# A change to a kernel

A Trainium2 kernel in raw Bass. Each change is traced through the code before it is run; then its result is given, and at the end why.

## The inputs

From the reference program:

~~~python
kernel_name = 'mk_sandwich_d1_jaxref_r4_9d0476'
~~~

The reference program's inputs, by name, type and shape:

~~~text
L0_attn_x: float32 [4, 1024, 256]
L0_attn_W_dq: float32 [64, 256]
L0_attn_W_uq: float32 [256, 64]
L0_attn_W_dkv: float32 [64, 256]
L0_attn_W_uk: float32 [256, 64]
L0_attn_W_uv: float32 [256, 64]
L0_attn_W_o: float32 [256, 256]
L0_ffn_Wg: float32 [256, 8]
L0_ffn_gamma: float32 [8, 256]
L0_ffn_beta: float32 [8, 256]
L0_ffn_W1: float32 [8, 256, 1024]
L0_ffn_b1: float32 [8, 1024]
L0_ffn_W2: float32 [8, 1024, 256]
L0_ffn_b2: float32 [8, 256]
~~~

## The kernel

This version passes the check below. Parts that the changes do not touch are left out, as marked.

~~~python
# ... lines 1 to 5 stand in the diff
F32 = mybir.dt.float32
F32R = mybir.dt.float32r
BF16 = mybir.dt.bfloat16
ALU = mybir.AluOpType
ACT = mybir.ActivationFunctionType
AX = mybir.AxisListType
P = 128
B, T, C = 4, 1024, 256
N = B * T
NH, HS, KVL = 16, 16, 64
CT = C // P
CH = 512
NCH = T // CH
TC = CH // P
TB = T // P
GH = 4
NG = NH // GH
KR = 3 * HS
KM = KR + 2
VW = HS + 1
LN_EPS = 1e-5
SCRATCH = "Internal"
def settle(eng, passed):
    eng.sem_inc(passed, 1)
class Store:
    def __init__(self, nc, ctx, tag):
        self.nc, self.ctx, self.tag = nc, ctx, tag
    def sb(self, name, shape, dt=F32):
        return self.ctx.enter_context(self.nc.sbuf_tensor(f"{self.tag}_{name}", shape, dt))
    def ps(self, name, shape, dt=F32):
# ... lines 36 to 42 stand in the diff
def add_slot(slots, s, g):
    slots["q"].append(s.sb(f"q{g}", [P, 2, T], F32R))
    slots["k"].append(s.sb(f"k{g}", [P, GH, T], F32R))
# ... lines 46 to 62 stand in the diff
        for dst, src in ((qg[rows[0]], q_hi), (kg[rows[0], e::2], k_hi), (qg[rows[1]], q_hi), (kg[rows[1], e::2], k_lo),
                         (qg[rows[2]], q_lo), (kg[rows[2], e::2], k_hi)):
# ... lines 65 to 72 stand in the diff
    with ExitStack() as ctx:
        s = Store(nc, ctx, "proj")
        ident = keep["ident"]
        hi = s.sb("hi", [P, 2, 4, CH], F32R)
        lo = s.sb("lo", [P, 2, 4, CH], F32R)
        v = s.sb("v", [P, 2, TC, NH, VW])
# ... lines 79 to 115 left out
        with nc.Block() as block:
            @block.sync
            def _(sp):
                for dst, src in ((ident[:], d["ident"]),
# ... lines 120 to 127 left out
                    sp.dma_start(dst, src).then_inc(w_in, 16)
# ... lines 129 to 132 left out
                def store(b):
                    for u in range(2):
                        c = b * 2 + u
                        cols = slice(u * CH, (u + 1) * CH)
                        for m, name in ((0, "qs"), (2, "ks")):
                            dst = d[name][bass.ds(b, 1)].rearrange("o k (m p) t -> (o k) p m t", p=P)
                            sp.wait_ge(hi_done, c * 4 + m + 2)
                            sp.dma_start(dst[0, :, :, cols], hi[:, u, m:m + 2].bitcast(F32)).then_inc(stored[u], 16)
                            sp.wait_ge(lo_done, c * 4 + m + 2 + 4)
                            sp.dma_start(dst[1, :, :, cols], lo[:, u, m:m + 2].bitcast(F32)).then_inc(stored[u], 16)
                        sp.wait_ge(v_kept, c * 4 + 4 + 2)
                        vs = d["vs"][bass.ds(b, 1)].rearrange("o p k w -> (o p) (k w)")
                        part = TC * NH * VW
# ... lines 146 to 151 left out
            def _(pool):
# ... lines 153 to 155 left out
                def deviation(c, u):
                    pool.wait_ge(mv_done, c * TC + TC)
# ... lines 158 to 163 left out
                for n, (dst, value) in enumerate(((mhalf[:], -0.5), (kvw[0:KVL], 0.0), (wuqT[KVL:P], 0.0),
                                                  (v[:, :, :, :, HS:VW], 1.0),
                                                  (slots["q"][0][:].bitcast(F32), 0.0))):
                    pool.memset(dst, value).then_inc(consts, 1)
# ... lines 168 to 178 left out
            def _(dve):
                def moments(c, u, n):
# ... lines 181 to 184 left out
                    dve.wait_ge(stats_done, c * TC + TC)
# ... lines 186 to 196 left out
                dve.memset(slots["k"][0][:].bitcast(F32), 0.0).then_inc(slots["init"][0], 1)
                dve.nop().then_inc(lo_done, 4)
# ... lines 199 to 205 left out
                dve.tensor_copy(kvw[KVL:P], psQ[KVL:P, 0:2, 0:C]).then_inc(kv_kept, 1)
                def body(b):
                    for u in range(2):
                        c = b * 2 + u
                        if exists(c + 2):
                            moments(c + 2, u, b + 2)
                        dve.wait_ge(stored[u], b * PER + 1)
                        for m in range(4):
                            dve.wait_ge(hi_done, c * 4 + m + 1)
                            dve.tensor_tensor(lo[:, u, m], psQ[:, m], hi[:, u, m], ALU.subtract).then_inc(lo_done, 1)
                        if exists(c + 2):
                            normalise(c + 2, u)
# ... lines 218 to 221 left out
            def _(act):
                act.nop().then_inc(z_kept, 1)
                act.nop().then_inc(v_kept, 2)
                for u in range(2):
                    act.nop().then_inc(stored[u], 1)
# ... lines 227 to 231 left out
                def body(b):
                    for u in range(2):
                        c = b * 2 + u
                        act.wait_ge(z_made, c + 1)
                        act.activation(z[:, u], psZ[:], ACT.Copy).then_inc(z_kept, 1)
                        if exists(c + 1):
                            keep_xT(c + 1, 1 - u)
                        act.wait_ge(stored[u], b * PER + 1)
                        for m in range(4):
                            act.wait_ge(qk_made, c * 4 + m + 1)
                            act.activation(hi[:, u, m], psQ[:, m], ACT.Copy).then_inc(hi_done, 1)
                            if m % 2 == 1:
                                act.wait_ge(v_made, c * 2 + m // 2 + 1)
                                for t in range(m - 1, m + 1):
                                    act.activation(v[:, u, t, :, 0:HS], psV[:, t % 2].rearrange("p (h w) -> p h w", h=NH),
                                                   ACT.Copy).then_inc(v_kept, 1)
                with act.Fori(0, B - 1) as b:
                    body(b)
                act.wait_ge(rows_stored, 32)
                for u in range(2):
# ... lines 252 to 258 stand in the diff
                def turn(c, u):
                    pe.wait_ge(xn_done, c + 1)
                    if not (isinstance(c, int) and c == 0):
                        pe.wait_ge(xT_kept, c)
                    for t in range(TC):
# ... lines 264 to 274 left out
                pe.matmul(psQ[KVL:P, 0, 0:C], amat[:], wdq[:], start=True, stop=True).then_inc(kv_made, 1)
                turn(0, 0)
                pe.wait_ge(kv_kept, 1)
                def body(b):
                    for u in range(2):
                        c = b * 2 + u
                        pe.wait_ge(xT_kept, c + 1)
                        pe.wait_ge(z_kept, c + 1)
                        for k in range(CT):
                            ins = pe.matmul(psZ[:], wz[:, k], xnT[:, u, k], start=(k == 0), stop=(k == CT - 1))
                        ins.then_inc(z_made, 1)
                        if exists(c + 1):
                            turn(c + 1, 1 - u)
                        pe.wait_ge(z_kept, c + 2)
                        for m in range(4):
                            pe.wait_ge(lo_done, c * 4 + m + 1)
                            w = wuqT[:, m * P:(m + 1) * P] if m < 2 else kvw[:, 0, (m - 2) * P:(m - 1) * P]
                            pe.matmul(psQ[:, m], w, z[:, u], start=True, stop=True).then_inc(qk_made, 1)
                            if m % 2 == 1:
                                pe.wait_ge(v_kept, c * 4 + (m - 1) + 2)
                                for t in range(m - 1, m + 1):
                                    ins = pe.matmul(psV[:, t % 2], z[:, u, t * P:(t + 1) * P], kvw[:, 1], start=True, stop=True)
                                ins.then_inc(v_made, 1)
                with pe.Fori(0, B - 1) as b:
                    body(b)
                body(B - 1)
# ... lines 301 to 308 stand in the diff
        out.append((heads, pieces))
    for e in range(2):
        add((e, e + 2), ((0, 0, P, 0), (4, CH, P, 8)))
    for e in range(2):
        add((e, e + 2), ((1, 0, 2 * P, 1),))
    for i in range(2, TB):
# ... lines 315 to 319 left out
        if i > 5:
            for h in range(GH):
                add((h,), ((i, CH, (i - 3) * P, 4 + i),))
    return out
UNITS = max_units()
# ... lines 325 to 351 stand in the diff
        ident, identb, future = keep["ident"], keep["identb"], keep["future"]
        y = keep["y"]
        pt = s.sb("pt", [P, NPT, GH, CH])
        raw = s.sb("raw", [P, HALF_W])
        raw_hi = s.sb("raw_hi", [P, HALF_W], F32R)
        for g in range(1, NSL):
            add_slot(slots, s, g)
        qg, kg, vg, loaded = slots["q"], slots["k"], slots["v"], slots["loaded"]
        pm = s.sb("pm", [P, 2, 2, GH, 2 * TB])
        mt = s.sb("mt", [GH * 2 * TB, P], F32R)
        ot = s.sb("ot", [P, CH])
        sums = s.sb("sums", [P, 2, TC, GH, VW])
        rec = s.sb("rec", [P, 2, TC, GH])
        minus = s.sb("minus", [P, TC, GH])
        onesb = s.sb("onesb", [1, CH], BF16)
        ps_s = [s.ps(f"ps_s{i}", [P, 2, CH]) for i in range(2)]
        ps_m = [s.ps(f"ps_m{i}", [P, CH]) for i in range(NBK)]
        ps_o = s.ps("ps_o", [P, CH])
        m_in = [s.sem(f"m_in{g}") for g in range(NSL)]
        started, masked = s.sem("started"), s.sem("masked")
        st_made, ex_done, pv_done, ot_done, rec_done, y_done = (
            s.sem(n) for n in ("st_made", "ex_done", "pv_done", "ot_done", "rec_done", "y_done"))
        bank_made = [s.sem(f"bank_made{i}") for i in range(NBK)]
# ... lines 375 to 446 stand in the diff
                pool.memset(minus[:], -1.0).then_inc(started, 1)
                for g in range(1, NSL):
# ... lines 449 to 506 stand in the diff
                    if whole:
                        pe.matmul(out[:, 0:squares * P].rearrange("p (s k) -> p s k", k=P), identb[:],
                                  future[:, CH - P:CH].unsqueeze(1).to_broadcast([P, squares, P]), start=True, stop=False)
                    for n, (i, k0, keys, h) in enumerate(pieces_of):
                        diag = m not in MASKED and k0 + keys == (i + 1) * P and not whole
                        end = (n + 1) * keys
                        ins = pe.matmul(out[:, end - keys:end], qg[slot][:, h // 2, i * P:(i + 1) * P],
                                        kg[slot][:, h, k0:k0 + keys], start=not whole,
                                        stop=not diag and (not whole or n == squares - 1))
# ... lines 516 to 631 stand in the diff
                    place += TC * (place >= TC)
                    if m in MASKED:
                        return dve.tensor_tensor_reduce(src, src, future[:, CH - keys:CH], 1.0, LOWEST, ALU.add, ALU.max,
                                                        pm[:, g % 2, 0, h, place:place + 1])
                    if len(pieces) > 1:
                        return dve.tensor_reduce(pm[:, g % 2, 0, h:h + 3:2, 0:TB + TC + 1:TB + TC].rearrange("p h s -> p s h"),
                                                 src.rearrange("p (s h k) -> p s h k", h=2, k=keys), AX.X, ALU.max)
                    if len(heads) > 1:
# ... lines 640 to 681 stand in the diff
NT = K * N // XT + E
CAP = N + XT
MOE_EPS = 1e-6
ROW = C + 2
TILES = N // P
def route(nc, d, keep):
    with ExitStack() as ctx:
# ... lines 689 to 692 left out
        slot = s.sb("slot", [P, K, TILES], mybir.dt.uint32)
        gb = keep["gb"]
        w1, w2 = keep["w1_0"], keep["w2_0"]
# ... lines 696 to 708 left out
        before = s.sb("before", [P, P], BF16)
# ... lines 710 to 717 left out
        which = s.sb("which", [P, K, TB])
        pick = s.sb("pick", [P, K, TB, E])
        taken = s.sb("taken", [P, TB, E], BF16)
        part = s.sb("part", [P, E])
# ... lines 722 to 749 left out
        stat, aggr, rs, step = s.sem("stat"), s.sem("aggr"), s.sem("rs"), s.sem("step")
# ... lines 751 to 764 left out
        with nc.Block() as block:
            @block.sync
            def _(sp):
                for dst, src in ((wg[:], d["wg"].rearrange("(k p) e -> p k e", p=P)), (before[:], d["before"]),
                                 (ei[:], d["ei"]), (ti[:], d["ti"]), (gam[:, 0], d["gamma"]), (gam[:, 1], d["beta"]),
                                 (etile[:], d["etile"]), (home[:], d["home"])):
                    sp.dma_start(dst, src).then_inc(c_in, 16)
# ... lines 772 to 789 left out
            def _(pool):
# ... lines 791 to 824 left out
            def _(dve):
                dve.wait_ge(consts, 3)
                def moments(n, src, call):
                    settle(dve, keep["passed"])
                    for t in range(TB):
                        dve.bn_stats(stats[:, n, t], src(t)).then_inc(stat, 1)
# ... lines 831 to 849 left out
                def pick_experts(b):
                    n = 0
                    def then(ins):
                        nonlocal n
                        n += 1
                        ins.then_inc(step, 1)
                        dve.wait_ge(step, b * STEPS_B + (n + START))
# ... lines 857 to 873 left out
                    dve.nop().then_inc(picked, 1)
# ... lines 875 to 880 left out
                    dve.tensor_copy(slot[:, :, bass.ds(b * TB, TB)], slot_f[:]).then_inc(slots_in, 1)
# ... lines 882 to 884 left out
                    dve.nop().then_inc(counting, 1)
# ... lines 886 to 889 left out
                def body(b):
                    moments(0, lambda t: head_tile(b + 1, t), b * 3 + 2)
                    if not isinstance(b, int):
                        pick_experts(b - 1)
                    normalise(b, b * 3 + 1)
                    moments(2, lambda t: xb[:, t], b * 3 + 3)
                    residual(b + 1)
                    moments(1, lambda t: head_tile(b + 1, t), b * 3 + 4)
                body(0)
                dve.wait_ge(c_in, 16 * 8)
                dve.tensor_copy(xh[:, :, C], home[:, 0:TILES]).then_inc(homes, 1)
                dve.wait_ge(consts, 4)
                dve.tensor_copy(zeros[:, :, C], home[:, TILES:]).then_inc(homes, 1)
                dve.memset(total[:], 0.0).then_inc(step, 1)
                dve.tensor_scalar(efirst[:], ei[:], float(CAP), None, ALU.mult).then_inc(step, 1)
                dve.wait_ge(step, START)
# ... lines 906 to 912 left out
                def then(ins):
                    nonlocal n
                    n += 1
                    ins.then_inc(step, 1)
                    dve.wait_ge(step, n)
# ... lines 918 to 920 left out
                dve.nop().then_inc(pad_known, 1)
                dve.nop().then_inc(weights_in, 1)
# ... lines 923 to 945 left out
                dve.nop().then_inc(rows_known, 1)
# ... lines 947 to 950 left out
            def _(act):
                act.nop().then_inc(turn_kept, 2)
                act.nop().then_inc(xf_kept, 1)
# ... lines 954 to 959 left out
                def keep_batch(b, call):
# ... lines 961 to 971 left out
                    act.activation(xf[:, bass.ds(b * TB, TB), :], xb[:], ACT.Copy).then_inc(xf_kept, 1)
# ... lines 973 to 979 left out
                act.activation(wgt[:, 1], de[:], ACT.Exp).then_inc(exp_done, 1)
            @block.tensor
            def _(pe):
                pe.wait_ge(c_in, 16 * 8)
                pe.nop().then_inc(gated, 2)
# ... lines 985 to 1014 left out
def experts(nc, d, keep):
    with ExitStack() as ctx:
        s = Store(nc, ctx, "moe")
        ident, base, gb = keep["ident"], keep["base"], keep["gb"]
        w1 = [keep["w1_0"], [s.sb(f"w1{p}", [P, CT, F], F32R) for p in "hl"]]
        w2 = [keep["w2_0"], [s.sb(f"w2{p}", [P, FT, C], F32R) for p in "hl"]]
# ... lines 1021 to 1034 left out
        ps_o = [s.ps(f"ps_o{i}", [P, C]) for i in range(2)]
# ... lines 1036 to 1038 left out
        rows_in, turned, xg_done, xh_done, xl_done, h_made, hf_done, hh_done, hl_done, up_done, out_made, o_done, stored = (
            s.sem(n) for n in ("rows_in", "turned", "xg_done", "xh_done", "xl_done", "h_made", "hf_done", "hh_done", "hl_done",
# ... lines 1041 to 1063 left out
        def part(q):
            return range(ENDS[q], ENDS[q + 1])
        def attention(eng, q):
            for t in part(q):
# ... lines 1068 to 1070 left out
                eng.tensor_tensor(z, z, y[:, b * NG + 1:(b + 1) * NG + 1, t % TB, :], ALU.add).then_inc(done[q], 1)
        def firsts(eng):
            return [eng.value_load(base[0:1, e:e + 1], min_val=e, max_val=NT - E + e) for e in range(E + 1)]
        def each(eng, first, expert, tile, late=None):
# ... lines 1075 to 1080 left out
        with nc.Block() as block:
            @block.sync
            def _(sp):
# ... lines 1084 to 1086 left out
                def fetch(slots):
                    sp.dma_start(rows[:], slots).then_inc(rows_in, 16)
# ... lines 1089 to 1107 left out
                def tile(q, r, i):
                    ahead = tile_slots(i + 2)
# ... lines 1110 to 1112 left out
                def leave(q, r):
                    if q + 1 < E // 2:
                        sp.wait_ge(out_made, first[q * 2 + r + 1])
                        settle(sp, keep["passed"])
                        sp.wait_ge(o_done, first[q * 2 + r + 1] * 2 + 2)
                        settle(sp, keep["passed"])
                        fill(q + 1, r)
                first = firsts(sp)
                each(sp, first, lambda q, r: None, tile, leave)
                sp.wait_ge(rows_in, first[E] * 16 + 32)
                settle(sp, keep["passed"])
                sp.wait_ge(o_free, first[E] + 1)
# ... lines 1125 to 1136 left out
            def _(pool):
                def read_tag(n):
                    pool.wait_ge(rows_in, n * 16)
                    settle(pool, keep["passed"])
                    pool.tensor_copy(tag[:], rows[:, :, C:ROW]).then_inc(tagged, 1)
                pool.memset(mhalf[:], -0.5).then_inc(consts, 1)
                read_tag(1)
                def tile(q, r, i):
# ... lines 1145 to 1164 left out
                    pool.nop().then_inc(o_free, 1)
# ... lines 1166 to 1181 left out
            def _(pe):
                pe.nop().then_inc(up_done, 1)
                def turn(n):
                    pe.wait_ge(rows_in, n * 16)
# ... lines 1186 to 1212 left out
                def expert(q, r):
# ... lines 1214 to 1217 left out
            def _(act):
# ... lines 1219 to 1234 left out
                def expert(q, r):
# ... lines 1236 to 1246 left out
            def _(dve):
# ... lines 1248 to 1265 left out
                def expert(q, r):
# ... lines 1267 to 1289 left out
def build(nc, d):
    with ExitStack() as ctx:
# ... lines 1292 to 1296 left out
        with ExitStack() as inner:
            slots = {part: [] for part in ("q", "k", "v", "loaded", "init")}
# ... lines 1299 to 1314 left out
def kernel(**inputs):
# ... lines 1316 to 1337 left out
    for name in _INS:
        arrays[name] = np.ascontiguousarray(arrays[name])
        d[name] = nc.dram_tensor(f"in_{name}", arrays[name].shape, mybir.dt.from_np(arrays[name].dtype),
                                 kind="ExternalInput").ap()
    d["qs"] = nc.dram_tensor("qs", (B, 2, NH * HS, T), F32, kind=SCRATCH).ap()
    d["ks"] = nc.dram_tensor("ks", (B, 2, NH * HS, T), F32, kind=SCRATCH).ap()
    d["vs"] = nc.dram_tensor("vs", (B, P, TB, NH * VW), F32, kind=SCRATCH).ap()
    d["ws"] = nc.dram_tensor("ws", (E, 2, 2, P, HALF_W), F32, kind=SCRATCH).ap()
# ... lines 1346 to 1352 left out
~~~

## The check

Each version is built for the chip and then run in the instruction-level simulator with its race detector on. The run must end, and the outputs must be finite and agree with the reference within bounds. A version can fail by a data race, a semaphore race, a deadlock, NaN or inf, wrong values, a read of memory that it has not written, or a refusal by the build. The simulator fills memory that was never written with NaN and refuses most reads of bytes that still belong to an earlier tile. The race detector takes semaphore waits and drains, with what follows from them, as order. Queue order serves between TensorE's matmuls and transposes, except in the row-tile case below; on another engine it does not order a compute instruction's write after an earlier compute instruction's read, whatever the distance. It also counts as data races, when nothing orders them, two engines on one PSUM bank and 32-partition quadrant, reads included; two matmuls from different row tiles of one tiling mode into one bank and quadrant; and two Pool instructions in which different Q7 cores both read or both write the same 16 partitions, the cores being counted from each operand's start partition. A wait on an engine's compute instruction covers its earlier compute instructions. Most reads of SBUF or PSUM bytes last written under another tensor's name are refused, padding included.

## Change 1, to the kernel above

~~~diff
--- before.py
+++ after.py
@@ -1,5 +1,4 @@
 from contextlib import ExitStack
-from itertools import islice
 import numpy as np
 import concourse.bass as bass
 from concourse import mybir
@@ -36,7 +35,7 @@
         return self.ctx.enter_context(self.nc.psum_tensor(f"{self.tag}_{name}", shape, dt))
     def sem(self, name):
         return self.ctx.enter_context(self.nc.semaphore(f"{self.tag}_{name}"))
-NSL = NG
+NSL = 3
 E, F = 8, 1024
 HALF_W = C * F // P
 assert B * NG == 2 * E
@@ -46,17 +45,17 @@
     slots["v"].append(s.sb(f"v{g}", [P, TB, GH * VW]))
     slots["loaded"].append(s.sem(f"loaded{g}"))
     slots["init"].append(s.sem(f"init{g}"))
-LOADS = 16 * (2 * 6 + 3) // NSL
+LOADS = 16 * (2 * 6 + 3)
 ONES = 16 * 2
 def load_ones(sp, d, slots, slot):
     for e in range(2):
         sp.dma_start(slots["k"][slot][64 * e + KR:64 * e + KM, e::2, :].bitcast(F32), d["rows01"][1]
                      ).then_inc(slots["loaded"][slot], 16)
-def load_group(sp, d, slots, b, g):
-    slot = g % NSL
+def load_group(sp, d, slots, group):
+    b, g, slot = group // NG, group % NG, group % NSL
     loaded, qg, kg = slots["loaded"][slot], slots["q"][slot], slots["k"][slot]
-    qs, ks = (d[n][bass.ds(b + g // NG, 1)].rearrange("o k c t -> (o k) c t") for n in ("qs", "ks"))
-    heads = slice(g % NG * GH * HS, (g % NG + 1) * GH * HS)
+    qs, ks = (d[n][b] for n in ("qs", "ks"))
+    heads = slice(g * GH * HS, (g + 1) * GH * HS)
     q_hi, q_lo, k_hi, k_lo = (t[part, heads].rearrange("(p e c) t -> e c p t", e=2, c=HS) for t in (qs, ks) for part in range(2))
     for e in range(2):
         rows = [slice(64 * e + n * HS, 64 * e + (n + 1) * HS) for n in range(3)]
@@ -65,8 +64,8 @@
             sp.dma_start(dst.bitcast(F32), src[e]).then_inc(loaded, 16)
     for e in range(2):
         sp.dma_start(qg[64 * e + KR:64 * e + KM].bitcast(F32), d["rows01"][0]).then_inc(loaded, 16)
-    w = slice(g % NG * GH * VW, (g % NG + 1) * GH * VW)
-    sp.dma_start(slots["v"][slot][:], d["vs"][bass.ds(b + g // NG, 1)].rearrange("o p k w -> (o p) k w")[:, :, w]
+    w = slice(g * GH * VW, (g + 1) * GH * VW)
+    sp.dma_start(slots["v"][slot][:], d["vs"][b][:, :, w]
                  ).then_inc(loaded, 16)
 STORES = 16 * (4 + 1)
 def project(nc, d, keep, slots):
@@ -252,7 +251,7 @@
                     act.wait_ge(stored[u], PER + 1)
                 act.wait_ge(slots["init"][0], 1)
                 load_ones(act, d, slots, 0)
-                load_group(act, d, slots, 0, 0)
+                load_group(act, d, slots, 0)
                 body(B - 1)
             @block.tensor
             def _(pe):
@@ -301,8 +300,9 @@
 BLOCKS = [(c, j) for c in range(NCH) for j in range((c + 1) * TC)]
 STEPS = [(c, j, p) for c, j in BLOCKS for p in range(2)]
 NB, NS = len(BLOCKS), len(STEPS)
-NPT = 4
+NPT = 6
 DIAG = [n for n, (c, j) in enumerate(BLOCKS) if j >= c * TC]
+PASSES = {1: (-4, -3, -2, -1), 9: (0, 1, 2, 3), 13: (4, 5), 17: (6, 7)}
 def max_units():
     out = []
     def add(heads, pieces):
@@ -325,27 +325,51 @@
 NU = len(UNITS)
 MASKED = [m for m, (heads, ((i, k0, keys, _), *more)) in enumerate(UNITS)
           if len(heads) == 1 and k0 + keys == (i + 1) * P]
-HALF = NU // 4 * 2
 NBK = 3
 LOWEST = -3.0e38
+AHEAD = 16
+DEALT = ((1, 0), (1, 3), (1, 0), (1, 0), (1, 0), (2, 0), (2, 0), (1, 0), (1, 0), (1, 3), (1, 0), (1, 0),
+         (1, 0), (1, 2), (1, 0), (1, 0), (1, 0), (1, 2), (2, 0), (1, 0), (1, 0), (2, 0), (1, 0), (1, 0))
+DEALT_FIRST = ((0, 0),) * 8 + ((3, 0), (3, 3), (3, 0), (3, 0), (3, 0), (3, 3), (3, 0), (3, 0),
+                               (3, 0), (3, 3), (2, 0), (1, 0), (2, 0), (2, 0), (1, 0), (1, 0))
+DEALT_SECOND = ((2, 0), (1, 3), (2, 0), (2, 0), (2, 0), (2, 0), (2, 0), (1, 0), (1, 0), (1, 3), (2, 0), (2, 0),
+                (2, 0), (1, 2), (1, 0), (1, 0), (1, 0), (1, 2), (2, 0), (1, 0), (1, 0), (2, 0), (1, 0), (1, 0))
+OUT_STEPS = (7, 15)
 def unit_keys(m):
     heads, pieces = UNITS[m]
     return len(heads) * sum(keys for _, _, keys, _ in pieces)
-DEALT = ((1, 0), (1, 2), (1, 0), (2, 0), (2, 0), (1, 0), (2, 0), (0, 0), (2, 0), (1, 3), (1, 0), (2, 0),
-         (2, 0), (2, 0), (0, 0), (2, 0), (2, 0), (1, 0), (1, 0), (1, 0), (2, 0), (1, 1), (0, 0), (2, 0))
-assert sum(map(sum, DEALT)) == NU
-def bank_jobs():
-    work = iter([("unit", 1, m) for m in range(HALF, NU)] + [("unit", 2, m) for m in range(HALF)])
-    out = []
-    for k, (early, late) in enumerate(DEALT):
-        extra = {7: [("out", 0, 0)], 15: [("out", 0, 1)], 17: [("turn", 1, 0), ("turn", 1, 1)]}.get(k, [])
-        out.append((list(islice(work, early)) + extra, list(islice(work, late))))
-    return out
-class Step(list):
-    early = 0
-AFTER = bank_jobs()
-JOBS = sum(len(x) + len(y) for x, y in AFTER)
-assert JOBS % NBK == 0 and NB % NPT == 0
+class Step:
+    def __init__(self):
+        self.early, self.late = [], []
+    def all(self):
+        return self.early + self.late
+def all_jobs():
+    first = [(("unit", 0, m), m) for m in range(NU)] + [(("turn", 0, 0), NU)]
+    number = len(first)
+    units = [("unit", g, m) for g in range(1, GROUPS) for m in range(NU)]
+    groups = []
+    for g in range(GROUPS):
+        steps = []
+        for k, (early, late) in enumerate((DEALT_FIRST, DEALT_SECOND)[g] if g < 2 else DEALT):
+            step = Step()
+            steps.append(step)
+            for jobs, count in ((step.early, early), (step.late, late)):
+                for _ in range(count):
+                    if units and units[0][1] <= g + 2 and not (units[0][1] == g + 2 and units[0][2] >= AHEAD):
+                        jobs.append((units.pop(0), number))
+                        number += 1
+                if jobs is step.early:
+                    more = [("out", g, c) for c in range(2) if k == OUT_STEPS[c] and g + c > 0]
+                    more += [("turn", g + 1, 0)] if k == (20 if g == 0 else 16) and g + 1 < GROUPS else []
+                    for job in more:
+                        jobs.append((job, number))
+                        number += 1
+        groups.append(steps)
+    assert not units
+    return first, groups, (("out", GROUPS, 0), number)
+GROUPS = B * NG
+FIRST, DEAL, LAST = all_jobs()
+NUMBER = {job: n for job, n in [*FIRST, *(j for steps in DEAL for step in steps for j in step.all())]}
 def attend(nc, d, keep, slots):
     with ExitStack() as ctx:
         s = Store(nc, ctx, "att")
@@ -375,72 +399,53 @@
         bank_read = [s.sem(f"bank_read{i}") for i in range(NBK)]
         raw_in, split_hi, split_lo, split_out = (s.sem(n) for n in ("raw_in", "split_hi", "split_lo", "split_out"))
         pm_done, nh_hi, nh_done = (s.sem(n) for n in ("pm_done", "nh_hi", "nh_done"))
-        def at(b, g, per, more):
-            return b * (NG * per) + (g * per + more)
-        def ahead(b, g, n):
-            return not isinstance(b, int) or b * NG + g + n < B * NG
-        first = [("unit", 0, m) for m in range(NU)] + [("unit", 1, m) for m in range(HALF)]
-        first[NU + 6:NU + 6] = [("turn", 0, 0), ("turn", 0, 1)]
-        def numbered(b):
-            out, n = [], len(first)
-            for g in range(NG):
-                steps = []
-                for k in range(NS):
-                    early, late = ([j for j in part if ahead(b, g, j[1])] for part in AFTER[k])
-                    steps.append(Step((j, n + i) for i, j in enumerate(early + late)))
-                    steps[-1].early = len(early)
-                    n += len(steps[-1])
-                out.append(steps)
-            return out, n
-        def turns(b, n):
-            return b * (JOBS * NG // NBK) + n // NBK
+        def made(n):
+            return bank_made[n % NBK], n // NBK + 1
+        def read(n):
+            return bank_read[n % NBK], n // NBK + 1
+        def group_in(g):
+            return loaded[g % NSL], ONES + (g // NSL + 1) * LOADS
+        def rows_in(g):
+            return m_in[g % NSL], (g // NSL + 1) * 64
         with nc.Block() as block:
             @block.sync
             def _(sp):
-                def max_rows(g, b, n):
-                    sp.wait_ge(bank_read[n % NBK], turns(b, n) + 1)
+                def max_rows(g):
+                    sp.wait_ge(*read(NUMBER["turn", g, 0]))
                     slot = g % NSL
                     for h in range(GH):
                         r = 64 * (h % 2) + KR
                         sp.dma_start(qg[slot][r:r + 2, h // 2, :].bitcast(F32).rearrange("k (t q) -> k t q", q=P),
                                      mt[h * 2 * TB:(h + 1) * 2 * TB, :].bitcast(F32)).then_inc(m_in[slot], 16)
-                def turn_job(steps):
-                    return next(n for step in steps for what, n in step if what == ("turn", 1, 0))
+                def fetch_raw(n):
+                    if n % 2 == 0:
+                        sp.dma_start(raw[:].rearrange("p (k f) -> p k f", k=CT),
+                                     d["w1"][n // 2].rearrange("(k p) f -> p k f", p=P)).then_inc(raw_in, 16)
+                    else:
+                        sp.dma_start(raw[:].rearrange("p (k c) -> p k c", c=C),
+                                     d["w2"][n // 2].rearrange("(k p) c -> p k c", p=P)).then_inc(raw_in, 16)
+                def keep_split(n):
+                    sp.wait_ge(split_lo, 2 * n + 2)
+                    sp.dma_start(d["ws"][n // 2, n % 2, 0], raw_hi[:].bitcast(F32)).then_inc(split_out, 16)
+                    sp.dma_start(d["ws"][n // 2, n % 2, 1], raw[:]).then_inc(split_out, 16)
+                    sp.wait_ge(split_out, 32 * n + 32)
+                    if n + 1 < GROUPS:
+                        fetch_raw(n + 1)
                 sp.wait_ge(slots["init"][2], 2)
                 load_ones(sp, d, slots, 2)
-                load_group(sp, d, slots, 0, 2)
-                def fetch_raw(expert, which):
-                    if which == 0:
-                        sp.dma_start(raw[:].rearrange("p (k f) -> p k f", k=CT),
-                                     d["w1"][bass.ds(expert, 1)].rearrange("o (k p) f -> (o p) k f", p=P)).then_inc(raw_in, 16)
-                    else:
-                        sp.dma_start(raw[:].rearrange("p (k c) -> p k c", c=C),
-                                     d["w2"][bass.ds(expert, 1)].rearrange("o (k p) c -> (o p) k c", p=P)).then_inc(raw_in, 16)
-                def keep_split(b, g):
-                    sp.wait_ge(split_lo, at(b, g, 2, 2))
-                    halves = d["ws"][bass.ds(b * (NG // 2) + g // 2, 1), g % 2]
-                    sp.dma_start(halves[0, 0], raw_hi[:].bitcast(F32)).then_inc(split_out, 16)
-                    sp.dma_start(halves[0, 1], raw[:]).then_inc(split_out, 16)
-                    sp.wait_ge(split_out, at(b, g, 32, 32))
-                    if ahead(b, g, 1):
-                        fetch_raw(b * (NG // 2) + (g + 1) // 2, (g + 1) % 2)
                 for u in range(2):
                     sp.wait_ge(keep["stored"][u], STORES * B + 1)
-                max_rows(0, 0, first.index(("turn", 0, 0)))
-                sp.wait_ge(slots["init"][3], 2)
-                load_ones(sp, d, slots, 3)
-                fetch_raw(0, 0)
-                def body(b):
-                    for g, steps in enumerate(numbered(b)[0]):
-                        if ahead(b, g, 3):
-                            sp.wait_ge(pv_done, at(b, g, NB, NPT))
-                            load_group(sp, d, slots, b, g + 3)
-                        if ahead(b, g, 1):
-                            max_rows(g + 1, b, turn_job(steps))
-                        keep_split(b, g)
-                with sp.Fori(0, B - 1) as b:
-                    body(b)
-                body(B - 1)
+                max_rows(0)
+                sp.wait_ge(*group_in(1))
+                load_group(sp, d, slots, 2)
+                fetch_raw(0)
+                for g in range(GROUPS):
+                    if 0 < g < GROUPS - 2:
+                        sp.wait_ge(pv_done, g * NB)
+                        load_group(sp, d, slots, g + 2)
+                    if g + 1 < GROUPS:
+                        max_rows(g + 1)
+                    keep_split(g)
             @block.gpsimd
             def _(pool):
                 pool.memset(onesb[:], 1.0).then_inc(started, 1)
@@ -449,58 +454,51 @@
                     pool.memset(qg[g][:].bitcast(F32), 0.0).then_inc(slots["init"][g], 1)
                     pool.memset(kg[g][:].bitcast(F32), 0.0).then_inc(slots["init"][g], 1)
                 pool.wait_ge(started, 2)
-                def divide(b, g, c, n):
-                    pool.wait_ge(bank_read[n % NBK], turns(b, n) + 1)
-                    pool.wait_ge(y_done, at(b, g, 2, c + 1))
+                def divide(g, c, n):
+                    pool.wait_ge(*read(n))
+                    if 2 * g + c > 2:
+                        pool.wait_ge(y_done, 2 * g + c - 2)
                     half = 1 - c
-                    dst = y[:, b * NG + g + c, half * TC:(half + 1) * TC, :].rearrange("p t (h w) -> p t h w", h=GH)
+                    dst = y[:, g + c, half * TC:(half + 1) * TC, :].rearrange("p t (h w) -> p t h w", h=GH)
                     got = sums[:, c]
                     pool.tensor_tensor(rec[:, c], got[:, :, :, HS], minus[:], ALU.pow).then_inc(rec_done, 1)
-                    pool.wait_ge(rec_done, at(b, g, 2, c + 1))
+                    pool.wait_ge(rec_done, 2 * g + c)
                     pool.tensor_tensor(dst, got[:, :, :, 0:HS], rec[:, c].unsqueeze(3).to_broadcast([P, TC, GH, HS]),
                                        ALU.mult).then_inc(y_done, 1)
-                def clear(b, g, blk):
+                def clear(g, blk):
                     c, j = BLOCKS[blk]
                     off = (j - c * TC) * P
-                    square = pt[:, blk % NPT, :, off:off + P]
-                    pool.wait_ge(ex_done, at(b, g, NS, 2 * blk + 2 + 2))
+                    square = pt[:, (g * NB + blk) % NPT, :, off:off + P]
+                    pool.wait_ge(ex_done, g * NS + 2 * blk + 2)
                     pool.affine_select(square, square, [[0, GH], [1, P]], ALU.is_ge, 0.0, base=0,
                                        channel_multiplier=-1).then_inc(masked, 1)
-                def split(b, g):
-                    pool.wait_ge(raw_in, at(b, g, 16, 16))
+                def split(g):
+                    pool.wait_ge(raw_in, 16 * g + 16)
                     for n in range(2):
                         part = slice(n * HALF_W // 2, (n + 1) * HALF_W // 2)
                         pool.tensor_copy(raw_hi[:, part], raw[:, part]).then_inc(split_hi, 1)
                     for n in range(2):
                         part = slice(n * HALF_W // 2, (n + 1) * HALF_W // 2)
-                        pool.wait_ge(split_hi, at(b, g, 2, n + 1))
+                        pool.wait_ge(split_hi, 2 * g + n + 1)
                         pool.tensor_tensor(raw[:, part].bitcast(F32R), raw[:, part], raw_hi[:, part], ALU.subtract
                                            ).then_inc(split_lo, 1)
-                for b in range(B):
-                    steps, after = numbered(b)
-                    for g in range(NG):
-                        for k, step in enumerate(steps[g]):
-                            if k == TB:
-                                split(b, g)
-                            if k % 2 == 1 and k // 2 in DIAG:
-                                clear(b, g, k // 2)
-                            for what, n in step:
-                                if what[0] == "out":
-                                    divide(b, g, what[2], n)
-                divide(B - 1, NG, 0, after)
+                for g, steps in enumerate(DEAL):
+                    for k, step in enumerate(steps):
+                        if k == TB:
+                            split(g)
+                        if k % 2 == 1 and k // 2 in DIAG:
+                            clear(g, k // 2)
+                        for what, n in step.all():
+                            if what[0] == "out":
+                                divide(g, what[2], n)
+                divide(GROUPS, 0, LAST[1])
             @block.tensor
             def _(pe):
-                pe.nop().then_inc(pv_done, NPT)
-                pe.wait_ge(started, 1)
-                pe.matmul(ps_o[:], onesb[:, 0:P], onesb[:], start=True, stop=True)
-                def free(b, n):
-                    if not (isinstance(b, int) and n < NBK):
-                        pe.wait_ge(bank_read[n % NBK], turns(b, n))
-                def unit(b, g, m, out):
+                def unit(g, m, out):
                     heads, pieces = UNITS[m]
                     slot = g % NSL
                     if m == 0:
-                        pe.wait_ge(loaded[slot], at(b, g // NSL * NSL, LOADS, NSL * LOADS + ONES))
+                        pe.wait_ge(*group_in(g))
                     pieces_of = [(i, k0, keys, h) for i, k0, keys, _ in pieces for h in heads]
                     squares = len(pieces_of)
                     whole = all(keys == P and k0 == i * P for i, k0, keys, _ in pieces_of)
@@ -516,116 +514,108 @@
                         if diag:
                             ins = pe.matmul(out[:, end - P:end], identb[:], future[:, CH - P:CH], start=False, stop=True)
                     return ins
-                def max_turn(b, g, half, out):
-                    if half == 1:
-                        return pe.nop()
-                    pe.wait_ge(nh_done, at(b, g, 1, 1))
+                def max_turn(g, _, out):
+                    pe.wait_ge(nh_done, g + 1)
                     settle(pe, keep["passed"])
                     return pe.transpose(out[0:GH * 2 * TB, 0:P], pm[:, g % 2, 1].rearrange("p h x -> p (h x)"), ident[:])
-                def turn_out(b, g, c, out):
-                    pe.wait_ge(ot_done, at(b, g, 2, c + 1))
+                def turn_out(g, c, out):
+                    pe.wait_ge(ot_done, 2 * g + c)
                     for t in range(TC):
                         ins = pe.transpose(out[:, t * P:(t + 1) * P], ot[:, t * P:(t + 1) * P], ident[:])
                     return ins
-                def jobs(b, g, todo):
-                    for (kind, more, m), n in todo:
-                        free(b, n)
+                def jobs(todo):
+                    for (kind, g, m), n in todo:
+                        if n >= NBK:
+                            pe.wait_ge(*read(n - NBK))
                         do = {"unit": unit, "turn": max_turn, "out": turn_out}[kind]
-                        do(b, g + more, m, ps_m[n % NBK]).then_inc(bank_made[n % NBK], 1)
-                def scores(b, g, k):
+                        do(g, m, ps_m[n % NBK]).then_inc(bank_made[n % NBK], 1)
+                def scores(g, k):
                     c, j, p = STEPS[k]
                     slot, out = g % NSL, ps_s[k % 2]
                     if k == 0:
-                        pe.wait_ge(m_in[slot], at(b, g // NSL * NSL, 16, 64))
-                    pe.wait_ge(ex_done, at(b, g, NS, k + 1))
+                        pe.wait_ge(*rows_in(g))
+                    if g * NS + k > 1:
+                        pe.wait_ge(ex_done, g * NS + k - 1)
                     off = max(0, (j - c * TC) * P)
                     for e in range(2):
                         ins = pe.matmul(out[:, e, off:CH], kg[slot][:, 2 * p + e, j * P:(j + 1) * P],
                                         qg[slot][:, p, c * CH + off:(c + 1) * CH], start=True, stop=True)
                     ins.then_inc(st_made, 1)
-                def values(b, g, blk):
+                def values(g, blk):
                     c, j = BLOCKS[blk]
                     slot = g % NSL
                     if blk in DIAG:
-                        pe.wait_ge(masked, at(b, g, len(DIAG), DIAG.index(blk) + 1))
+                        pe.wait_ge(masked, g * len(DIAG) + DIAG.index(blk) + 1)
                     else:
-                        pe.wait_ge(ex_done, at(b, g, NS, 2 * blk + 2 + 2))
-                    if j == 0:
-                        pe.wait_ge(ot_done, at(b, g, 2, 1 + c))
+                        pe.wait_ge(ex_done, g * NS + 2 * blk + 2)
+                    if j == 0 and g + c > 0:
+                        pe.wait_ge(ot_done, 2 * g + c)
                     off = max(0, (j - c * TC) * P)
                     for h in range(GH):
                         ins = pe.matmul(ps_o[32 * h:32 * h + VW, off:CH], vg[slot][:, j, h * VW:(h + 1) * VW],
-                                        pt[:, blk % NPT, h, off:CH], start=(j == 0), stop=(j == (c + 1) * TC - 1))
+                                        pt[:, (g * NB + blk) % NPT, h, off:CH], start=(j == 0), stop=(j == (c + 1) * TC - 1))
                     ins.then_inc(pv_done, 1)
-                jobs(0, 0, [(what, n) for n, what in enumerate(first)])
-                def body(b):
-                    for g, steps in enumerate(numbered(b)[0]):
-                        for k in range(NS):
-                            scores(b, g, k)
-                            jobs(b, g, steps[k][:steps[k].early])
-                            if k % 4 == 1:
-                                for blk in (k // 2 - 2, k // 2 - 1):
-                                    if blk >= 0:
-                                        values(b, g, blk)
-                                    elif b + g > 0:
-                                        values(b, g - 1, NB + blk)
-                            jobs(b, g, steps[k][steps[k].early:])
-                for b in range(B):
-                    body(b)
-                for blk in (NB - 2, NB - 1):
-                    values(B - 1, NG - 1, blk)
-                jobs(B - 1, NG, [(("out", 0, 0), numbered(B - 1)[1])])
+                def values_pass(g, k):
+                    for blk in PASSES[k]:
+                        if blk >= 0:
+                            values(g, blk)
+                        elif g > 0:
+                            values(g - 1, NB + blk)
+                pe.wait_ge(started, 1)
+                pe.matmul(ps_o[:], onesb[:, 0:P], onesb[:], start=True, stop=True)
+                jobs(FIRST)
+                for g, steps in enumerate(DEAL):
+                    for k, step in enumerate(steps):
+                        scores(g, k)
+                        jobs(step.early)
+                        if k in PASSES:
+                            values_pass(g, k)
+                        jobs(step.late)
+                values_pass(GROUPS, 1)
+                jobs([LAST])
             @block.scalar
             def _(act):
-                act.nop().then_inc(ex_done, 2)
-                act.nop().then_inc(y_done, 2)
                 act.wait_ge(slots["init"][1], 2)
                 load_ones(act, d, slots, 1)
-                load_group(act, d, slots, 0, 1)
-                def fill_mt(b, g, half, n, at_b):
-                    act.wait_ge(bank_made[n % NBK], turns(at_b, n) + 1)
-                    if half == 1:
-                        act.nop().then_inc(bank_read[n % NBK], 1)
-                        return
-                    if not (isinstance(b, int) and b * NG + g == 0):
-                        act.wait_ge(m_in[(g - 1) % NSL], at(b, (g - 1) // NSL * NSL, 16, 64))
+                load_group(act, d, slots, 1)
+                def fill_mt(g, n):
+                    act.wait_ge(*made(n))
+                    if g > 0:
+                        act.wait_ge(*rows_in(g - 1))
                     act.activation(mt[:], ps_m[n % NBK][0:GH * 2 * TB, 0:P], ACT.Copy).then_inc(bank_read[n % NBK], 1)
-                def keep_out(b, g, c):
-                    act.wait_ge(pv_done, at(b, g, NB, NPT + TC * c))
+                def keep_out(g, c):
+                    act.wait_ge(pv_done, g * NB + TC * c)
                     act.activation(ot[:], ps_o[:], ACT.Copy).then_inc(ot_done, 1)
-                def keep_sums(b, g, c, n):
-                    act.wait_ge(bank_made[n % NBK], turns(b, n) + 1)
-                    act.wait_ge(y_done, at(b, g, 2, c + 1))
+                def keep_sums(g, c, n):
+                    act.wait_ge(*made(n))
+                    if 2 * g + c > 2:
+                        act.wait_ge(y_done, 2 * g + c - 2)
                     got = ps_m[n % NBK][:].rearrange("p (t h w) -> p t h w", t=TC, h=GH)
                     act.activation(sums[:, c], got[:, :, :, 0:VW], ACT.Copy).then_inc(bank_read[n % NBK], 1)
-                for n, (kind, _, half) in enumerate(first):
-                    if kind == "turn":
-                        fill_mt(0, 0, half, n, 0)
-                def body(b):
-                    for g, steps in enumerate(numbered(b)[0]):
-                        for k, (c, j, p) in enumerate(STEPS):
-                            blk = k // 2
-                            act.wait_ge(st_made, at(b, g, NS, k + 1))
-                            act.wait_ge(pv_done, at(b, g, NB, blk + 1))
-                            off = max(0, (j - c * TC) * P)
-                            act.activation(pt[:, blk % NPT, 2 * p:2 * p + 2, off:CH], ps_s[k % 2][:, :, off:CH],
-                                           ACT.Exp, scale=HS ** -0.5).then_inc(ex_done, 1)
-                            if k == 2:
-                                keep_out(b, g, 0)
-                            if k == 10:
-                                keep_out(b, g, 1)
-                            for what, n in steps[k]:
-                                if what[0] == "turn":
-                                    fill_mt(b, g + 1, what[2], n, b)
-                                if what[0] == "out":
-                                    keep_sums(b, g, what[2], n)
-                for b in range(B):
-                    body(b)
-                keep_out(B, 0, 0)
-                keep_sums(B - 1, NG, 0, numbered(B - 1)[1])
+                fill_mt(0, NUMBER["turn", 0, 0])
+                for g, steps in enumerate(DEAL):
+                    for k, (c, j, p) in enumerate(STEPS):
+                        blk = g * NB + k // 2
+                        act.wait_ge(st_made, g * NS + k + 1)
+                        if blk >= NPT:
+                            act.wait_ge(pv_done, blk - NPT + 1)
+                        off = max(0, (j - c * TC) * P)
+                        act.activation(pt[:, blk % NPT, 2 * p:2 * p + 2, off:CH], ps_s[k % 2][:, :, off:CH],
+                                       ACT.Exp, scale=HS ** -0.5).then_inc(ex_done, 1)
+                        if k == 2 and g > 0:
+                            keep_out(g, 0)
+                        if k == 10:
+                            keep_out(g, 1)
+                        for what, n in steps[k].all():
+                            if what[0] == "turn":
+                                fill_mt(what[1], n)
+                            if what[0] == "out":
+                                keep_sums(g, what[2], n)
+                keep_out(GROUPS, 0)
+                keep_sums(GROUPS, 0, LAST[1])
             @block.vector
             def _(dve):
-                def unit(b, g, m, src):
+                def unit(g, m, src):
                     heads, pieces = UNITS[m]
                     _, _, keys, place = pieces[0]
                     h, src = heads[0], src[:, 0:unit_keys(m)]
@@ -640,42 +630,36 @@
                         return dve.tensor_reduce(pm[:, g % 2, 0, h:h + 3:2, place],
                                                  src.rearrange("p (h k) -> p h k", k=keys), AX.X, ALU.max)
                     return dve.tensor_reduce(pm[:, g % 2, 0, h, place:place + 1], src, AX.X, ALU.max)
-                def negate(b, g, n, at_b, stage):
+                def negate(g, stage):
                     top, high, low = pm[:, g % 2, 0], pm[:, g % 2, 1, :, 0:TB], pm[:, g % 2, 1, :, TB:2 * TB]
                     if stage == 0:
-                        for i in range(n - NBK, n):
-                            dve.wait_ge(bank_read[i % NBK], turns(at_b, i) + 1)
+                        for m in range(NU - NBK, NU):
+                            dve.wait_ge(*read(NUMBER["unit", g, m]))
                         dve.tensor_reduce(top[:, :, TC:TB], top[:, :, TB:2 * TB].rearrange("p h (k t) -> p h t k", k=2), AX.X,
                                           ALU.max).then_inc(pm_done, 1)
                     elif stage == 1:
-                        dve.wait_ge(pm_done, at(b, g, 1, 1))
+                        dve.wait_ge(pm_done, g + 1)
                         dve.tensor_reduce(high.bitcast(F32R), top[:, :, 0:TB].unsqueeze(3), AX.X, ALU.max, negate=True
                                           ).then_inc(nh_hi, 1)
                     else:
-                        dve.wait_ge(nh_hi, at(b, g, 1, 1))
+                        dve.wait_ge(nh_hi, g + 1)
                         pair = pm[:, g % 2, :, :, 0:TB].rearrange("p k h t -> p h t k")
                         dve.tensor_reduce(low, pair, AX.X, ALU.add, negate=True).then_inc(nh_done, 1)
-                def job(b, g, what, n):
-                    kind, more, m = what
-                    bank = n % NBK
-                    if kind != "unit":
-                        return
-                    dve.wait_ge(bank_made[bank], turns(b, n) + 1)
-                    unit(b, g + more, m, ps_m[bank]).then_inc(bank_read[bank], 1)
-                    if m < 3 and not (isinstance(b, int) and b * NG + g + more == 0):
-                        negate(b, g + more - 1, n, b, m)
-                    if m == NU - 1 and not ahead(b, g + more, 1):
-                        for stage in range(3):
-                            negate(b, g + more, n + 1, b, stage)
-                for n, what in enumerate(first):
-                    job(0, 0, what, n)
-                def body(b):
-                    for g, steps in enumerate(numbered(b)[0]):
-                        for k in range(NS):
-                            for what, n in steps[k]:
-                                job(b, g, what, n)
-                for b in range(B):
-                    body(b)
+                def jobs(todo):
+                    for (kind, g, m), n in todo:
+                        if kind != "unit":
+                            continue
+                        dve.wait_ge(*made(n))
+                        unit(g, m, ps_m[n % NBK]).then_inc(bank_read[n % NBK], 1)
+                        if m < 3 and g > 1:
+                            negate(g - 1, m)
+                        if m == NU - 1 and g in (0, GROUPS - 1):
+                            for stage in range(3):
+                                negate(g, stage)
+                jobs(FIRST)
+                for steps in DEAL:
+                    for step in steps:
+                        jobs(step.all())
 K = 2
 FT = F // P
 XT = 256
~~~

### Trace

1. Hunks in order.
- Imports: `islice` dropped.
- `NSL` goes from 4 to 3, which sets the number of q/k/v slots and of the `loaded`, `init` and `m_in` semaphores.
- `LOADS` loses its division. `load_group` takes a flat group number.
- `NPT` goes from 4 to 6 (`pt` buffers). `PASSES`, `DEALT*`, `all_jobs` and `NUMBER` replace `bank_jobs`.
- attend, SP: unrolled loads, max rows and weight splits.
- attend, Pool: `divide`, `clear` and `split` on flat counts.
- attend, PE: priming nops gone, one turn per group, values in batches.
- attend, ACT: priming nops gone, `pt` wait by global block.
- attend, DVE: negation at units 0..2 of the next group.

2. Space and shapes. One slot is q 8192 + k 16384 + v 8·68·4 = 2176 bytes, so 26752 are freed. Two more `pt` buffers cost 2·4·512·4 = 16384. SBUF shrinks and PSUM is untouched. `d[n][b]` is [2, 256, 1024], so `t[part, heads]` is 64 rows as before. `d["ws"][n // 2, n % 2, 0]` is [P, HALF_W]. Legal.

3. Does `LOADS` match the DMAs? `load_group` issues 2·6 + 2 + 1 = 15, or 240. `load_ones` adds 32. `group_in(0)` = 32 + 240 = 272 and `group_in(3)` = 512. The counts agree.

4. How many units are there? The old assert `sum(map(sum, DEALT)) == NU` gives 38 from its printed pairs. 38 + 4 = 42 is divisible by 3, as the other assert demands. NB = 12, NS = 24, GROUPS = 16.

5. The deal by hand. FIRST: units 0..37 of group 0, then turn 0 as n = 38.
- Group 0: `DEALT_FIRST` sums to 42 through k=19, 44 at k=20 early, 48 at the end.
- So group 2 has units 0..5 out before turn 1, and 0..9 by the end.
- Group 1: 33 through k=15, 34 at k=16. 10 + 34 = 44 puts group 3's units 0..5 before turn 2. The row holds 45, but `AHEAD` stops at 10 + 44 = 54, which is 16 units ahead.
- Group 2 on: 27 at k=16 early, 16 + 27 = 43, units 0..4 of g+2 out. 38 per group returns to 16 ahead.
- Group 14: the last 22 units of group 15 end by k=13, before turn 15. Group 15 deals none, so `assert not units` holds.

6. Can a turn wait for a negation not yet reached? `max_turn` waits `nh_done, g + 1`. For 1 ≤ g ≤ 14 DVE issues the stages at units 0, 1, 2 of g+1. Step 5 has those units on PE before the turn in every group (6, 6, then 5 units). Groups 0 and 15 negate at `m == NU - 1`, also before their turns. `pm_done`, `nh_hi` and `nh_done` each step once per group, in order. There is no cycle here.

7. `pm` is double buffered, and DVE queue order does not order a write after an earlier read. Does unit (g+2, 0) overwrite `top` while stage 2 of g reads it? Stage 2 increments `nh_done`. PE waits for it in turn g, dealt in group g-1 (FIRST for g=0). Unit (g+2, 0) comes later on PE, and DVE takes `dve.wait_ge(*made(n))` before writing. The same chain covers the turn's read of `pm[:, g % 2, 1]` against stage 1 of g+2. Ordered.

8. Slot reuse with three slots: `load_group(sp, d, slots, g + 2)` overwrites the slot of g-1. `sp.wait_ge(pv_done, g * NB)` without the old priming means all values of groups 0..g-1. The last come in `PASSES[1]` at k=1 of group g, after every unit and score of g-1. That increment covers PE's earlier instructions. The max-row DMAs into the slot landed before `rows_in(g - 1)`, which PE waited for. Group 2's load into a fresh slot follows `slots["init"][2], 2`.

9. Does PE need group g+2 before SP can load it? In group 1, unit (3, 0) is the 29th deal, at k=13. In a middle group it is the 23rd, also k=13. The load needs only k=1 of that group, plus `keep_split(g - 1)`, whose Pool split is at k=8 of the group before. Group 2's load is issued before SP's loop. `group_in(1)` comes from ACT's loads, issued before ACT waits on PE. No circular wait.

10. `pt` with six buffers: ACT waits `pv_done, blk - NPT + 1`.
- k=4 (blk 2) needs the previous group's blk 8: the pass at k=1.
- k=12 (blk 6) needs blk 0: the pass at k=9.
- k=20 (blk 10) needs blk 4: the pass at k=13.
- k=2 of the next group needs blk 7: the pass at k=17.

In reverse, the pass at k=9 needs `masked` of blk 3, cleared after exp 7, with scores up to 9 already issued. The pass at k=1 needs exp 23 of the group before, whose scores are issued. All waits can be met. NB = 12 is a multiple of 6, and PE, ACT and Pool index the same slot.

11. `ps_o` and `ot`. Keep number (g, c) is 2g+c: (0,1) is 1, (1,0) is 2, (16,0) is 32. `values` at j=0 waits `ot_done, 2 * g + c`, so (0, 4) waits 1 and (1, 0) waits 2. Block 0 of group 0 follows only the ones matmul. That matmul has one row against 128 later, but both stationary operands start at partition 0, so the two are not the different row tiles whose PSUM writes, the Trainium skill says, need software order. The path `st_made`, `ex_done`, `masked` orders the pair in any case. `ot` is rewritten at k=10 and at the next k=2, after ACT's `made` waits for the outs of k=7 and k=15.

12. Pool counts: (0,1) takes `rec_done` to 1 and waits 1. (1,1) is 3 and waits `y_done` 1 before rewriting `rec[:, 1]`. `keep_sums` waits likewise before `sums`. The dropped out (0,0) leaves `y[:, 0]`'s second half unwritten. The printed reader takes `b * NG + 1:(b + 1) * NG + 1`, from index 1. Lines 1068 to 1070 are left out.

13. Banks: job n waits `read(n - NBK)`, and each reader waits `made(n)`, so increments on one `bank_read` are serial whether DVE or ACT makes them. SP's, Pool's and DVE's waits name one increment each. `m_in` for g+3 rises only after ACT and PE passed their waits for g. `mt` is rewritten after `rows_in(g - 1)`. Outs at k=7 and k=15 need keeps from k=2 and k=10, whose values ran at k=1 and k=9.

14. Scores: `ex_done` g·24 + k - 1 is exp k-2, the previous user of `ps_s[k % 2]`. Splits: fetch n+1 follows `split_out` 32n + 32, and Pool waits 16g + 16. Removed names (`at`, `ahead`, `HALF`, `Step.early` as a count) have no printed user left.

15. No fault was found. The riskiest access is the load into the slot of g-1, closed by `sp.wait_ge(pv_done, g * NB)`. Next is the turn's dependence on units of the group ahead, closed by the deal in step 5. The remaining doubt is in unprinted lines. The forecast is a pass.

Verdict before the run: it passes the check (chance of passing: 87 in 100).

### Result

The version passed the check. It also gave the right result on a Trainium2 chip.

## Why change 1 passed

A near version read memory that it had not written, or went out of bounds:

~~~text
RuntimeError: Attempt to read data for psum tensor att_ps_o (id: 10) accessed memory that's potentially conflicting with
  - proj_psV (line 35, 
~~~

From that version to this one:

~~~diff
--- before.py
+++ after.py
@@ -333,6 +333,6 @@
 DEALT_FIRST = ((0, 0),) * 8 + ((3, 0), (3, 3), (3, 0), (3, 0), (3, 0), (3, 3), (3, 0), (3, 0),
                                (3, 0), (3, 3), (2, 0), (1, 0), (2, 0), (2, 0), (1, 0), (1, 0))
-DEALT_SECOND = ((1, 0), (1, 3), (1, 0), (2, 0), (2, 0), (2, 0), (2, 0), (1, 0), (1, 0), (1, 3), (2, 0), (1, 0),
-                (1, 0), (1, 2), (1, 0), (1, 0), (1, 0), (1, 2), (2, 0), (2, 0), (2, 0), (2, 0), (1, 0), (1, 0))
+DEALT_SECOND = ((2, 0), (1, 3), (2, 0), (2, 0), (2, 0), (2, 0), (2, 0), (1, 0), (1, 0), (1, 3), (2, 0), (2, 0),
+                (2, 0), (1, 2), (1, 0), (1, 0), (1, 0), (1, 2), (2, 0), (1, 0), (1, 0), (2, 0), (1, 0), (1, 0))
 OUT_STEPS = (7, 15)
 def unit_keys(m):
@@ -388,4 +388,5 @@
         rec = s.sb("rec", [P, 2, TC, GH])
         minus = s.sb("minus", [P, TC, GH])
+        onesb = s.sb("onesb", [1, CH], BF16)
         ps_s = [s.ps(f"ps_s{i}", [P, 2, CH]) for i in range(2)]
         ps_m = [s.ps(f"ps_m{i}", [P, CH]) for i in range(NBK)]
@@ -448,9 +449,10 @@
             @block.gpsimd
             def _(pool):
+                pool.memset(onesb[:], 1.0).then_inc(started, 1)
                 pool.memset(minus[:], -1.0).then_inc(started, 1)
                 for g in range(1, NSL):
                     pool.memset(qg[g][:].bitcast(F32), 0.0).then_inc(slots["init"][g], 1)
                     pool.memset(kg[g][:].bitcast(F32), 0.0).then_inc(slots["init"][g], 1)
-                pool.wait_ge(started, 1)
+                pool.wait_ge(started, 2)
                 def divide(g, c, n):
                     pool.wait_ge(*read(n))
@@ -560,4 +562,6 @@
                         elif g > 0:
                             values(g - 1, NB + blk)
+                pe.wait_ge(started, 1)
+                pe.matmul(ps_o[:], onesb[:, 0:P], onesb[:], start=True, stop=True)
                 jobs(FIRST)
                 for g, steps in enumerate(DEAL):
~~~

The easiest place to break is the padding of `ps_o`. `values` writes only `ps_o[32 * h:32 * h + VW, off:CH]`. With VW = 17 and four heads that is 68 of 128 partitions, so rows 17 to 31 of each quadrant never receive a value. `keep_out` nevertheless copies everything: `act.activation(ot[:], ps_o[:], ACT.Copy)`.

What keeps this legal is `pe.matmul(ps_o[:], onesb[:, 0:P], onesb[:], start=True, stop=True)`. It writes all 128 partitions and 512 columns once, under the name `att_ps_o`, before any value. Its operand is filled by `pool.memset(onesb[:], 1.0)`, and `pe.wait_ge(started, 1)` stands before it. The change moves this matmul behind the new helpers but keeps it ahead of `jobs(FIRST)`.

The near version lacks the tile, the memset and the matmul. Its `DEALT_SECOND` differs too: it puts only units 0 and 1 of group 3 before turn 2, which waits for a negation issued at unit 2, but that is a second fault and not the one its message reports. Its message refuses a read of `att_ps_o` over bytes of `proj_psV`. The message does not print the reading instruction, but `keep_out` is the only printed reader of `ps_o`. The deciding rule is the checker's: most reads of SBUF or PSUM bytes last written under another tensor's name are refused, padding included.

The rest holds by counts: three slots guarded by `pv_done`, six `pt` buffers, and a deal that puts units 0 to 2 of the next group before each of turns 1 to 14.

The trace in hindsight. The forecast was right. Steps 5 to 10 decided it, and the recount agrees: 6, 6, then 5 units of the group ahead stand before turns 1, 2 and 3 to 14, `group_in(3)` is 512, and the `pt` waits are met at the passes of k=1, 9, 13 and 17. One gap: step 11 weighs the ones matmul only as a row-tile order question. It does not see that the matmul fills the 60 padding partitions that `keep_out` reads, and step 15 names the slot load as the riskiest access instead. Step 12 leaned on left-out lines for the unwritten `y[:, 0]`; the pass settles that doubt for the simulator.

To carry over. When a schedule rewrite moves or drops a one-time fill of a PSUM tile, compare the partitions the later matmuls write with those the evacuating copy reads, since this checker refuses padding last written under another tensor's name.
